# Score blocks and attention output in the fused decoder layer: the order of matmuls and PSUM evacuation by the Vector and Scalar engines

A Trainium2 kernel in raw Bass, reviewed for correctness before it was run.

## The reference

~~~python
import numpy as np
import jax
import jax.numpy as jnp
def _softmax(x, axis=-1):
    return jax.nn.softmax(x, axis=axis)
def _gelu(x):
    return jax.nn.gelu(x, approximate=True)
def _silu(x):
    return jax.nn.silu(x)
def _sigmoid(x):
    return jax.nn.sigmoid(x)
def _layernorm(x, axis=-1, eps=1e-05):
    m = jnp.mean(x, axis=axis, keepdims=True)
    v = jnp.var(x, axis=axis, keepdims=True)
    return (x - m) / jnp.sqrt(v + eps)
def _scatter_add(tgt, idx, src, axis=0):
    return tgt.at[idx].add(src)
def _segment_sum(src, seg, n):
    return jax.ops.segment_sum(src, seg, n)
kernel_name = 'mk_decoder_postln_d1_seqx_r4_f1f54d'
def setup_inputs(seed: int=0):
    np.random.seed(seed)
    _w = jnp.asarray
    def _rec_inputs():
        import jax
        import jax.numpy as jnp
        _rk = jax.random.key(seed)
        x = -0.000125 + 0.9999 * jax.random.normal(jax.random.fold_in(_rk, 1), (2, 512, 1024), jnp.float32)
        _lenS = 512 - jax.random.randint(jax.random.fold_in(_rk, 7), (2,), 0, max(1, 512 // 4) + 1, jnp.int32)
        _lenS2 = 1024 - jax.random.randint(jax.random.fold_in(_rk, 8), (2,), 0, max(1, 1024 // 4) + 1, jnp.int32)
        _ctx_4096P = jax.random.normal(jax.random.fold_in(_rk, 11), (2, 16, 1024), jnp.float32)
        _ctx_4096c = jax.random.dirichlet(jax.random.fold_in(_rk, 511), 0.3 * jnp.ones((16,), jnp.float32), (2, 1024))
        _ctx_4096t = jnp.einsum('bsk,bkd->bsd', _ctx_4096c, _ctx_4096P)
        _ctx_4096t = _ctx_4096t * jax.lax.rsqrt(jnp.mean(jnp.square(_ctx_4096t)) + 1e-12) * 0.953939
        ctx_4096 = -5.72187e-05 + 0.999849 * (_ctx_4096t + 0.3 * jax.random.normal(jax.random.fold_in(_rk, 611), (2, 1024, 1024), jnp.float32))
        return (x, ctx_4096)
    x, ctx_4096 = _rec_inputs()
    def _L0_attn_setup():
        import jax, jax.numpy as jnp
        import numpy as np
        BATCH, SEQ, HIDDEN = (2, 1024, 1024)
        HEADS, HEAD_DIM, BLOCK = (32, 128, 64)
        LAYER_IDX, N_LAYERS = (1, 32)
        EPS = 1e-05
        def _decays():
            base = 1.0 / 2.0 ** (8.0 / HEADS)
            exponent = jnp.arange(HEADS, dtype=jnp.float32) + 1.0
            factor = 1.0 - LAYER_IDX / (N_LAYERS - 1 + 1e-05) + 1e-05
            slope = (base ** exponent * factor)[:, None, None]
            r = jnp.arange(BLOCK, dtype=jnp.float32) + 1.0
            q_decay = jnp.exp(-slope * r[:, None])
            k_decay = jnp.exp(-slope * (BLOCK - r)[:, None])
            diff = r[:, None] - r[None, :]
            diag = slope[None] * diff[None, None]
            diag = jnp.where(diag >= 0, -diag, -jnp.inf)
            diag_decay = jnp.exp(diag)
            block_decay = jnp.exp(-slope * BLOCK)
            return (q_decay, k_decay, diag_decay, block_decay)
        key = jax.random.key(seed)
        ks = jax.random.split(key, 5)
        s = 0.02
        return {'hidden_states': jax.random.normal(ks[0], (BATCH, SEQ, HIDDEN), jnp.float32), 'qkv_w': jax.random.normal(ks[1], (3 * HEADS * HEAD_DIM, HIDDEN), jnp.float32) * s, 'out_w': jax.random.normal(ks[2], (HIDDEN, HEADS * HEAD_DIM), jnp.float32) * s, 'gate_w': jax.random.normal(ks[3], (HEADS * HEAD_DIM, HIDDEN), jnp.float32) * s, 'norm_w': jnp.ones((HEADS * HEAD_DIM,), jnp.float32)}
    _L0_attn_all = _L0_attn_setup()
    _L0_attn_in = {k: v for k, v in _L0_attn_all.items() if k in ('qkv_w', 'out_w', 'gate_w', 'norm_w')}
    del _L0_attn_all
    def _L0_xattn_setup():
        import jax, jax.numpy as jnp
        import numpy as np
        QMIN = 0.0
        QMAX = 255.0
        def fake_quant(x, scale, zp):
            s = scale.reshape(())
            z = zp.reshape(())
            q = jnp.clip(jnp.round(x / s + z), QMIN, QMAX)
            return (q - z) * s
        key = jax.random.key(seed)
        k1, k2 = jax.random.split(key)
        B, M, K, N = (4, 512, 1024, 1024)
        x1 = jax.random.normal(k1, (B, M, K), dtype=jnp.float32)
        x2 = jax.random.normal(k2, (B, K, N), dtype=jnp.float32)
        x1_scale = jnp.full((1,), 8.0 / 255.0, dtype=jnp.float32)
        x1_zp = jnp.full((1,), 128.0, dtype=jnp.float32)
        x2_scale = jnp.full((1,), 8.0 / 255.0, dtype=jnp.float32)
        x2_zp = jnp.full((1,), 128.0, dtype=jnp.float32)
        return {'x1': x1, 'x2': x2, 'x1_scale': x1_scale, 'x1_zp': x1_zp, 'x2_scale': x2_scale, 'x2_zp': x2_zp}
    _L0_xattn_all = _L0_xattn_setup()
    _L0_xattn_in = {k: v for k, v in _L0_xattn_all.items() if k in ('x1_scale', 'x1_zp', 'x2_scale', 'x2_zp')}
    del _L0_xattn_all
    def _L0_ffn_setup():
        import jax, jax.numpy as jnp
        import numpy as np
        B, L, H, Dh, M = (4, 512, 16, 64, 256)
        D = H * Dh
        key = jax.random.key(seed)
        kx, ku, kd, kp = jax.random.split(key, 4)
        x = jax.random.normal(kx, (B, L, D), dtype=jnp.float32)
        up = jax.random.normal(ku, (H, Dh, M), dtype=jnp.float32)
        down = jax.random.normal(kd, (H, M, Dh), dtype=jnp.float32)
        perm = jax.random.permutation(kp, D)
        return {'x': x, 'up': up, 'down': down, 'perm': perm}
    _L0_ffn_all = _L0_ffn_setup()
    _L0_ffn_in = {k: v for k, v in _L0_ffn_all.items() if k in ('up', 'down', 'perm')}
    del _L0_ffn_all
    return {'x': x, 'ctx_4096': ctx_4096, 'L0_attn_qkv_w': _L0_attn_in['qkv_w'], 'L0_attn_out_w': _L0_attn_in['out_w'], 'L0_attn_gate_w': _L0_attn_in['gate_w'], 'L0_attn_norm_w': _L0_attn_in['norm_w'], 'L0_xattn_x1_scale': _L0_xattn_in['x1_scale'], 'L0_xattn_x1_zp': _L0_xattn_in['x1_zp'], 'L0_xattn_x2_scale': _L0_xattn_in['x2_scale'], 'L0_xattn_x2_zp': _L0_xattn_in['x2_zp'], 'L0_ffn_up': _L0_ffn_in['up'], 'L0_ffn_down': _L0_ffn_in['down'], 'L0_ffn_perm': _L0_ffn_in['perm']}
def reference(x, ctx_4096, L0_attn_qkv_w, L0_attn_out_w, L0_attn_gate_w, L0_attn_norm_w, L0_xattn_x1_scale, L0_xattn_x1_zp, L0_xattn_x2_scale, L0_xattn_x2_zp, L0_ffn_up, L0_ffn_down, L0_ffn_perm):
    import jax
    import jax.numpy as jnp
    def _L0_attn_ref(hidden_states, qkv_w, out_w, gate_w, norm_w):
        import jax, jax.numpy as jnp
        import numpy as np
        BATCH, SEQ, HIDDEN = (2, 1024, 1024)
        HEADS, HEAD_DIM, BLOCK = (32, 128, 64)
        LAYER_IDX, N_LAYERS = (1, 32)
        EPS = 1e-05
        def _decays():
            base = 1.0 / 2.0 ** (8.0 / HEADS)
            exponent = jnp.arange(HEADS, dtype=jnp.float32) + 1.0
            factor = 1.0 - LAYER_IDX / (N_LAYERS - 1 + 1e-05) + 1e-05
            slope = (base ** exponent * factor)[:, None, None]
            r = jnp.arange(BLOCK, dtype=jnp.float32) + 1.0
            q_decay = jnp.exp(-slope * r[:, None])
            k_decay = jnp.exp(-slope * (BLOCK - r)[:, None])
            diff = r[:, None] - r[None, :]
            diag = slope[None] * diff[None, None]
            diag = jnp.where(diag >= 0, -diag, -jnp.inf)
            diag_decay = jnp.exp(diag)
            block_decay = jnp.exp(-slope * BLOCK)
            return (q_decay, k_decay, diag_decay, block_decay)
        b, s, _ = hidden_states.shape
        h, d, bs = (HEADS, HEAD_DIM, BLOCK)
        nb = s // bs
        q_decay, k_decay, diag_decay, block_decay = _decays()
        qkv = jax.nn.silu(hidden_states @ qkv_w.T)
        qkv = qkv.reshape(b, s, h, 3, d)
        q = jnp.moveaxis(qkv[:, :, :, 0], 2, 1)
        k = jnp.moveaxis(qkv[:, :, :, 1], 2, 1)
        v = jnp.moveaxis(qkv[:, :, :, 2], 2, 1)
        def to_blocks(x):
            return jnp.moveaxis(x.reshape(b, h, nb, bs, d), 2, 0)
        qb, kb, vb = (to_blocks(q), to_blocks(k), to_blocks(v))
        def step(kv, blk):
            cq, ck, cv = blk
            scores = jnp.einsum('bhnd,bhmd->bhnm', cq, ck) * diag_decay
            intra = jnp.einsum('bhnm,bhmd->bhnd', scores, cv)
            inter = jnp.einsum('bhnd,bhde->bhne', cq * q_decay, kv)
            kv_next = kv * block_decay + jnp.einsum('bhnd,bhne->bhde', ck * k_decay, cv)
            return (kv_next, intra + inter)
        kv0 = jnp.zeros((b, h, d, d), hidden_states.dtype)
        _, out_blocks = jax.lax.scan(step, kv0, (qb, kb, vb))
        attn = jnp.moveaxis(out_blocks, 0, 2)
        attn = attn.reshape(b, h, s, d).transpose(0, 2, 1, 3).reshape(b, s, h * d)
        xf = attn.astype(jnp.float32)
        xf = xf * jax.lax.rsqrt(jnp.mean(xf * xf, axis=-1, keepdims=True) + EPS)
        normed = norm_w * xf.astype(attn.dtype)
        gate = jax.nn.sigmoid(hidden_states @ gate_w.T)
        return gate * normed @ out_w.T
    def _L0_xattn_ref(x1, x2, x1_scale, x1_zp, x2_scale, x2_zp):
        import jax, jax.numpy as jnp
        import numpy as np
        QMIN = 0.0
        QMAX = 255.0
        def fake_quant(x, scale, zp):
            s = scale.reshape(())
            z = zp.reshape(())
            q = jnp.clip(jnp.round(x / s + z), QMIN, QMAX)
            return (q - z) * s
        q1 = fake_quant(x1, x1_scale, x1_zp)
        q2 = fake_quant(x2, x2_scale, x2_zp)
        return jnp.matmul(q1, q2)
    def _L0_ffn_ref(x, up, down, perm):
        import jax, jax.numpy as jnp
        import numpy as np
        B, L, H, Dh, M = (4, 512, 16, 64, 256)
        D = H * Dh
        b, l, Dm = x.shape
        h, d = (up.shape[0], up.shape[1])
        unperm = jnp.argsort(perm)
        t = x.reshape(b * l, Dm)
        t = t[:, perm]
        t = t.reshape(b * l, h, d)
        t = jnp.einsum('bhd,hdm->bhm', t, up)
        t = jax.nn.gelu(t, approximate=False)
        t = jnp.einsum('bhm,hmd->bhd', t, down)
        t = t.reshape(b * l, h * d)
        t = t[:, unperm]
        out = t.reshape(b, l, Dm)
        return out
    x = _layernorm(x + _L0_attn_ref(x, L0_attn_qkv_w, L0_attn_out_w, L0_attn_gate_w, L0_attn_norm_w), axis=-1)
    x = _layernorm(x + _L0_xattn_ref(x, ctx_4096, L0_xattn_x1_scale, L0_xattn_x1_zp, L0_xattn_x2_scale, L0_xattn_x2_zp), axis=-1)
    x = _layernorm(x + _L0_ffn_ref(x, L0_ffn_up, L0_ffn_down, L0_ffn_perm), axis=-1)
    return x
_drawn_inputs = setup_inputs
def setup_inputs(seed=0):
    import zlib
    import numpy as np
    out = dict(_drawn_inputs(seed))
    spreads = {'L0_attn_norm_w': (1.0, 0.2)}
    factors = {}
    for name, (base, spread) in spreads.items():
        noise = np.random.default_rng([zlib.crc32(name.encode()), seed]).standard_normal(out[name].shape)
        drawn = base * np.exp(spread * noise) if base else spread * noise
        out[name] = jnp.asarray(drawn.astype(out[name].dtype))
    for name, factor in factors.items():
        out[name] = (out[name] * factor).astype(out[name].dtype)
    return out
~~~

## The kernel before

This version failed with a data race:

~~~text
PsumBankConflict: PSUM bank conflict (core 0): DVE READ(bank5) and the earlier PE WRITE(bank5) both use PSUM bank 5, partitions 0-31, and nothing orders them: the earlier instruction is PE instruction #276 and engine DVE is only synchronized with PE instructions through #270. Two engines may not access one 2048-byte PSUM bank within the same 32-partition quadrant at the same time, reads included and whether or not their bytes overlap (here partitions 0-127 on PE and 0-127 on DVE): the bank is one single-ported RAM per partition and the hardware does not arbitrate. On trn2 the NEFF runs to completion and NRT reports TRAINIUM_NC_ERROR_TYPE_PSUM_COLLISION (NRT_EXEC_COMPLETED_WITH_ERR, code 1004), a colliding read can return corrupted data and a colliding Activation or DVE write is mostly dropped; measured for every pairing of a PE write, an Activation read or write and a DVE read or write in one block, clean across quadrants and across banks. Order the two with a semaphore wait, or put them on different banks. (neuron-cc's scheduler fences such pairs, in a pass concourse does not run; Tile serializes the accesses to each PSUM bank.)
Prior Instruction I-608 :  PE Matmult out=[dt.float32@bank5_set+384:[[512, 128], [1, 128]]] in=[dt.float16@q_split_set+384:[[1024, 128], [1, 128]], dt.float16@k_split_set+896:[[1024, 128], [1, 128]]] start_tensor_calc=False stop_tensor_calc=True tile_size=(128, 128) tile_position=(0, 0)  update:S[pe_done]++1
[cut]
~~~

~~~python
import concourse.bass as bass
from concourse import mybir
from contextlib import ExitStack
F32 = mybir.dt.float32
F16 = mybir.dt.float16
BF16 = mybir.dt.bfloat16
I32 = mybir.dt.int32
ALU = mybir.AluOpType
ACT = mybir.ActivationFunctionType
P = 128
B, S, D = 2, 512, 1024
KT = D // P
ST = S // P
H, HD = 32, 128
GH = 2
NG = H // GH
CTX = 1024
FH, FD, FM = 16, 64, 256
FP = FH * FD // P
HALF = 512
W_SCALE = 64.0
G_SCALE = 1.0 / 16.0
EPS = 1e-5
Q_MAX = 255.0
Q_MID = 128.0
ROUND = 1.5 * 2.0 ** 23
LAYER_IDX, N_LAYERS = 1, 32
class Event:
    def __init__(self, sem):
        self.sem, self.count = sem, 0
class Stream:
    def __init__(self, engine):
        self.engine, self.met = engine, {}
    def wait(self, *tokens):
        for token in tokens:
            if token is None:
                continue
            event, value = token
            if self.met.get(event, 0) < value:
                self.met[event] = value
                self.engine.wait_ge(event.sem, value)
    def do(self, fn, signal=None, by=1):
        ins = fn(self.engine)
        if signal is None:
            return None
        ins.then_inc(signal.sem, by)
        signal.count += by
        return signal, signal.count
class Banks:
    def __init__(self, banks):
        self.banks, self.free, self.at = banks, [None] * len(banks), 0
    def take(self):
        i, self.at = self.at, (self.at + 1) % len(self.banks)
        return i, self.banks[i], self.free[i]
def decoder_program(nc, x_t, x_n, w_qk, w_v, w_gate, w_out, norm_w, decay, ident, ctx_in, quant, up, down,
                    perm, out_b, scratch_b):
    stack = ExitStack()
    with stack:
        def sb(name, shape, dt):
            return stack.enter_context(nc.sbuf_tensor(name, shape, dt))
        def event(name):
            return Event(stack.enter_context(nc.semaphore(name)))
        stage_x = [sb(f"x_split{b}", [P, 2, KT, S], F16) for b in range(B)]
        x_hl = [t[:, :, :, :] for t in stage_x]
        ctx_q = [t[:, :, :, :].rearrange("p a k n -> p (a k n)").bitcast(BF16)
                  .rearrange("p (k n) -> p k n", k=KT) for t in stage_x]
        acc = [sb(f"acc{b}", [P, ST, D], F32) for b in range(B)]
        x2p = [a[:, :, :].rearrange("p t d -> p (t d)").rearrange("p (k s) -> p k s", k=KT) for a in acc]
        w_head = [sb(f"w_head{i}", [P, 3, 2, KT, P], F16) for i in range(2)]
        w_vg = sb("w_v_group", [P, 2, KT, GH * HD], F16)
        w_og = sb("w_out_group", [P, GH, 2, D], F16)
        NSTAGE = 3
        raw = [sb(f"raw{i}", [P, D], F32) for i in range(NSTAGE)]
        decay_sb = [sb(f"decay{i}", [P, S], F32) for i in range(2)]
        q_hl = sb("q_split", [P, 2, S], F16)
        k_hl = sb("k_split", [P, 2, S], F16)
        v_hl = sb("v_split", [P, B, 2, ST, GH * HD], F16)
        silu32 = [sb(f"silu32_{i}", [P, S], F32) for i in range(3)]
        sig32 = [sb(f"sig32_{i}", [P, S], F32) for i in range(2)]
        gate32 = [sb(f"gate32_{i}", [P, S], F32) for i in range(2)]
        NS = sum(S - P * j for j in range(ST))
        s32 = sb("scores32", [P, NS], F32)
        s_hl = sb("scores_split", [P, 2, NS], F16)
        g32 = sb("gated32", [P, S], F32)
        g_hl = sb("gated_split", [P, GH, B, 2, S], F16)
        sq32 = sb("square32", [P, S], F32)
        ssq = sb("ssq", [P, B, S], F32)
        nw_sb = sb("norm_w_sb", [P, H], F32)
        ident32 = sb("ident32", [P, P], F32)
        ident16 = sb("ident16", [P, P], BF16)
        ones32 = sb("ones32", [P, P], F32)
        ones16 = sb("ones16", [P, P], BF16)
        perm_sb = sb("perm_sb", [P, KT], I32)
        quant_sb = sb("quant_sb", [P, 4], F32)
        qc = sb("quant_consts", [P, 12], F32)
        eps_sb = sb("eps_sb", [P, 2], F32)
        up_hl = sb("up_split", [P, 2, FP, FM], F16)
        down_hl = sb("down_split", [P, 2, FH * 2, FD], F16)
        q1_n = sb("q1_n", [P, D], BF16)
        q1_t = sb("q1_t", [P, KT, P], BF16)
        ctx_row = sb("ctx_row", [P, D], F32)
        stats = sb("stats", [P, 2, 6], F32)
        small = sb("small", [P, 16], F32)
        h32 = [silu32[0], silu32[1]]
        h_hl = [sb(f"h_split{i}", [P, 2, S], F16) for i in range(4)]
        mean_b = gate32[0]
        rstd_b = gate32[1]
        banks = [stack.enter_context(nc.psum_tensor(f"bank{i}", [P, HALF], F32)) for i in range(8)]
        ring = Banks(banks[0:4])
        sring = Banks(banks[4:7])
        av_bank = banks[7]
        raw_in = [event(f"raw_in{i}") for i in range(NSTAGE)]
        decay_in = [event(f"decay_in{i}") for i in range(2)]
        const_in = event("const_in")
        pe = event("pe_done")
        act = event("act_done")
        dve = event("dve_done")
        pool = event("pool_done")
        raw_out = [event(f"raw_out{i}") for i in range(NSTAGE)]
        gathered = event("gathered")
        stored = event("stored")
        SP, PE, AC, DV, PL = (Stream(e) for e in (nc.sync, nc.tensor, nc.scalar, nc.vector, nc.gpsimd))
        raw_free = [None] * NSTAGE
        raw_at = [0]
        def load(src, n=D):
            i = raw_at[0] % NSTAGE
            raw_at[0] += 1
            SP.wait(*(raw_free[i] or ()))
            t = SP.do(lambda e: e.dma_start(raw[i][:, 0:n], src), raw_in[i], 16)
            return i, t
        def split(src, n, scale, hi, lo, ready, dst_free, shape=None):
            view = src if shape is None else shape(src)
            AC.wait(*ready, *dst_free)
            t_hi = AC.do(lambda e: e.activation(hi, view, ACT.Copy, scale=scale), act)
            DV.wait(*ready, t_hi)
            t_lo = DV.do(lambda e: e.scalar_tensor_tensor(out=lo, in0=view, scalar=scale, in1=hi,
                                                          op0=ALU.mult, op1=ALU.subtract), dve)
            return t_hi, t_lo
        def load_split(src, n, scale, hi, lo, dst_free=()):
            i, t = load(src, n)
            t_hi, t_lo = split(raw[i][:, 0:n], n, scale, hi, lo, [t], dst_free)
            raw_free[i] = (t_lo,)
            return t_lo
        for dst, src in ((nw_sb, norm_w), (ident32, ident), (perm_sb, perm), (quant_sb, quant)):
            t_const = SP.do(lambda e, dst=dst, src=src: e.dma_start(dst[:, :], src), const_in, 16)
        DV.do(lambda e: e.memset(ones32[:, :], 1.0), dve)
        DV.do(lambda e: e.memset(ones16[:, :], 1.0), dve)
        DV.do(lambda e: e.memset(eps_sb[:, 0:1], EPS), dve)
        DV.do(lambda e: e.memset(eps_sb[:, 1:2], EPS / (G_SCALE * W_SCALE) ** -2), dve)
        t_ones = DV.do(lambda e: e.memset(ssq[:, :, :], 0.0), dve)
        DV.wait(t_const)
        t_ident = DV.do(lambda e: e.tensor_copy(ident16[:, :], ident32[:, :]), dve)
        (S1, Z1, S2, Z2) = (quant_sb[:, i:i + 1] for i in range(4))
        INV1, INV2, C1, C2, S12, C1S, C2S, KC = (qc[:, i:i + 1] for i in range(8))
        def dchain(fn):
            t = DV.do(fn, dve)
            DV.wait(t)
            return t
        DV.wait(t_ident)
        dchain(lambda e: e.reciprocal(INV1, S1))
        dchain(lambda e: e.reciprocal(INV2, S2))
        dchain(lambda e: e.tensor_scalar(C1, Z1, -1.0, Q_MID, ALU.mult, ALU.add))
        dchain(lambda e: e.tensor_scalar(C2, Z2, -1.0, Q_MID, ALU.mult, ALU.add))
        dchain(lambda e: e.tensor_tensor(S12, S1, S2, ALU.mult))
        dchain(lambda e: e.tensor_tensor(C1S, C1, S12, ALU.mult))
        dchain(lambda e: e.tensor_tensor(C2S, C2, S12, ALU.mult))
        dchain(lambda e: e.tensor_tensor(KC, C1S, C2, ALU.mult))
        t_qc = dchain(lambda e: e.tensor_scalar(KC, KC, float(CTX), None, ALU.mult))
        head_ready, head_free = {}, {0: (), 1: ()}
        v_ready, v_free = {}, []
        o_ready, o_free = {}, []
        decay_ready, decay_free = {}, {0: (), 1: ()}
        def prefetch_head(h):
            slot = h % 2
            wt = w_head[slot]
            tokens = []
            for c, src in ((0, w_qk[h, 0]), (1, w_qk[h, 1]), (2, w_gate[h])):
                hi = wt[:, c, 0].rearrange("p k m -> p (k m)")
                lo = wt[:, c, 1].rearrange("p k m -> p (k m)")
                tokens.append(load_split(src, D, W_SCALE, hi, lo, head_free[slot]))
            head_ready[h] = tokens
            SP.wait(*decay_free[slot])
            decay_ready[h] = SP.do(lambda e: e.dma_start(decay_sb[slot][:, :], decay[h]), decay_in[slot], 16)
        def prefetch_v(g):
            half = KT // 2
            tokens = []
            for i in range(2):
                src = w_v[g, :, i * half * GH * HD:(i + 1) * half * GH * HD]
                hi = w_vg[:, 0, i * half:(i + 1) * half].rearrange("p k m -> p (k m)")
                lo = w_vg[:, 1, i * half:(i + 1) * half].rearrange("p k m -> p (k m)")
                tokens.append(load_split(src, D, W_SCALE, hi, lo, v_free))
            v_ready[g] = tokens
        def prefetch_o(g):
            o_ready[g] = [load_split(w_out[g * GH + i], D, W_SCALE, w_og[:, i, 0, :], w_og[:, i, 1, :], o_free)
                          for i in range(GH)]
        def three(out, pairs, signal=True):
            n = 3 * len(pairs)
            m = 0
            for (a_hi, a_lo), (b_hi, b_lo) in pairs:
                for a, b_ in ((a_hi, b_hi), (a_hi, b_lo), (a_lo, b_hi)):
                    m += 1
                    t = PE.do(lambda e, a=a, b_=b_, m=m: e.matmul(out, a, b_, start=m == 1, stop=m == n),
                              pe if (m == n and signal) else None)
            return t
        silu_at = [0]
        sig_at = [0]
        silu_free = [(), (), ()]
        sig_free = [(), ()]
        def silu_split(bank, t_mm, n, hi, lo, dst_free, shape=lambda a: a):
            si, gi = silu_at[0] % 3, sig_at[0] % 2
            silu_at[0] += 1
            sig_at[0] += 1
            s_, g_ = silu32[si][:, 0:n], sig32[gi][:, 0:n]
            AC.wait(t_mm, *sig_free[gi])
            t_sig = AC.do(lambda e: e.activation(g_, bank[:, 0:n], ACT.Sigmoid, scale=1.0 / W_SCALE), act)
            DV.wait(t_mm, t_sig, *silu_free[si])
            t_s = DV.do(lambda e: e.scalar_tensor_tensor(out=s_, in0=bank[:, 0:n], scalar=1.0 / W_SCALE, in1=g_,
                                                         op0=ALU.mult, op1=ALU.mult), dve)
            sig_free[gi] = (t_s,)
            AC.wait(t_s, *dst_free)
            t_hi = AC.do(lambda e: e.activation(hi, shape(s_), ACT.Copy), act)
            DV.wait(t_hi)
            t_lo = DV.do(lambda e: e.tensor_tensor(lo, shape(s_), hi, ALU.subtract), dve)
            silu_free[si] = (t_lo,)
            return t_s, (t_hi, t_lo)
        x_ready = []
        def load_x():
            for k in range(KT):
                i, t = load(x_t[:, k, :])
                toks = []
                for b in range(B):
                    _, t_lo = split(raw[i][:, b * S:(b + 1) * S], S, 1.0, x_hl[b][:, 0, k], x_hl[b][:, 1, k], [t], ())
                    toks.append(t_lo)
                raw_free[i] = (toks[-1],)
                x_ready.append(toks)
        state = {"q": (), "k": (), "qk_free": (), "gate": {}, "gate_free": [(), ()], "v": {}, "v_free": (),
                 "s": (), "s32_free": (), "s_free": (), "g": {}, "g_free": (), "sq": (), "ssq": t_ones, "acc": {},
                 "g32_free": (), "sq_free": ()}
        av_free = []
        x_last_read = [None, None]
        def project(h, b, c):
            i, bank, free = ring.take()
            PE.wait(free, *head_ready[h])
            PE.wait(x_ready[-1][b])
            wt = w_head[h % 2]
            t = three(bank[:, :], [((wt[:, c, 0, k], wt[:, c, 1, k]), (x_hl[b][:, 0, k], x_hl[b][:, 1, k]))
                                   for k in range(KT)])
            if c == 2:
                slot = (h * B + b) % 2
                g_ = gate32[slot]
                AC.wait(t, *state["gate_free"][slot])
                t_g = AC.do(lambda e: e.activation(g_[:, :], bank[:, :], ACT.Sigmoid, scale=1.0 / W_SCALE), act)
                state["gate"][(h, b)] = (slot, t_g)
                ring.free[i] = t_g
                head_free[h % 2] = (t,)
                x_last_read[b] = t
            else:
                dst = (q_hl, k_hl)[c]
                t_free, ready = silu_split(bank, t, S, dst[:, 0], dst[:, 1], state["qk_free"])
                ring.free[i] = t_free
                state["qk"[c]] = ready
        def project_v(g):
            for b in range(B):
                for s in range(ST):
                    i, bank, free = ring.take()
                    PE.wait(free, *v_ready[g])
                    PE.wait(x_ready[-1][b])
                    cols = slice(s * P, (s + 1) * P)
                    t = three(bank[:, 0:GH * HD],
                              [((x_hl[b][:, 0, k, cols], x_hl[b][:, 1, k, cols]), (w_vg[:, 0, k], w_vg[:, 1, k]))
                               for k in range(KT)])
                    t_free, ready = silu_split(bank, t, GH * HD, v_hl[:, b, 0, s], v_hl[:, b, 1, s], state["v_free"])
                    ring.free[i] = t_free
                    state["v"][(g, b)] = ready
            v_free[:] = [t]
        offs = [sum(S - P * i for i in range(j)) for j in range(ST)]
        def scores(h, b):
            ia, bank_a, free_a = sring.take()
            ib, bank_b, free_b = sring.take()
            ic, bank_c, free_c = sring.take()
            PE.wait(free_a, free_b, free_c, *state["q"], *state["k"])
            places = {0: bank_a[:, 0:S], 1: bank_b[:, 0:S - P], 2: bank_c[:, 0:S - 2 * P], 3: bank_b[:, S - P:S]}
            slot = h % 2
            t_last = None
            for j in (0, 1, 2, 3):
                n = S - P * j
                cols, keys = slice(j * P, S), slice(j * P, (j + 1) * P)
                out = places[j]
                t = three(out, [((k_hl[:, 0, keys], k_hl[:, 1, keys]), (q_hl[:, 0, cols], q_hl[:, 1, cols]))])
                DV.wait(t, decay_ready[h], *state["s32_free"])
                t_last = DV.do(lambda e, out=out, n=n, j=j: e.tensor_tensor(s32[:, offs[j]:offs[j] + n], out,
                                                                           decay_sb[slot][:, 0:n], ALU.mult), dve)
            state["qk_free"] = (t,)
            sring.free[ia] = sring.free[ib] = sring.free[ic] = t_last
            decay_free[slot] = (t_last,)
            AC.wait(t_last, *state["s_free"])
            t_hi = AC.do(lambda e: e.activation(s_hl[:, 0, :], s32[:, :], ACT.Copy), act)
            DV.wait(t_hi)
            t_lo = DV.do(lambda e: e.tensor_tensor(s_hl[:, 1, :], s32[:, :], s_hl[:, 0, :], ALU.subtract), dve)
            state["s32_free"] = (t_lo,)
            state["s"] = (t_hi, t_lo)
        def attend(h, b):
            g, hh = h // GH, h % GH
            PE.wait(*av_free, *state["s"], *state["v"][(g, b)])
            out = av_bank
            n_mm = 3 * ST
            m = 0
            for j in range(ST):
                n = S - P * j
                cols = slice(hh * HD, (hh + 1) * HD)
                vh, vl = v_hl[:, b, 0, j, cols], v_hl[:, b, 1, j, cols]
                sh, sl = s_hl[:, 0, offs[j]:offs[j] + n], s_hl[:, 1, offs[j]:offs[j] + n]
                for a, b_ in ((vh, sh), (vh, sl), (vl, sh)):
                    m += 1
                    t = PE.do(lambda e, a=a, b_=b_, m=m, j=j: e.matmul(out[:, j * P:S], a, b_, start=m == 1,
                                                                       stop=m == n_mm), pe if m == n_mm else None)
            state["s_free"] = (t,)
            state["v_free"] = (t,)
            slot, t_gate = state["gate"].pop((h, b))
            AC.wait(t, *state["sq_free"])
            t_sq = AC.do(lambda e: e.activation(sq32[:, :], out[:, :], ACT.Square), act)
            DV.wait(t, t_gate, *state["g32_free"])
            t_g = DV.do(lambda e: e.scalar_tensor_tensor(out=g32[:, :], in0=out[:, :], scalar=nw_sb[:, h:h + 1],
                                                         in1=gate32[slot][:, :], op0=ALU.mult, op1=ALU.mult), dve)
            state["gate_free"][slot] = (t_g,)
            av_free[:] = [t_sq, t_g]
            DV.wait(t_sq, state["ssq"])
            t_ssq = DV.do(lambda e: e.tensor_tensor(ssq[:, b], ssq[:, b], sq32[:, :], ALU.add), dve)
            state["ssq"] = t_ssq
            state["sq_free"] = (t_ssq,)
            ready = split(g32[:, :], S, G_SCALE, g_hl[:, hh, b, 0], g_hl[:, hh, b, 1], [t_g], state["g_free"])
            state["g32_free"] = (ready[1],)
            state["g"][(h, b)] = ready
        def out_product(g, b):
            ready = [t for i in range(GH) for t in state["g"].pop((g * GH + i, b))]
            for s in range(ST):
                for half in range(2):
                    i, bank, free = ring.take()
                    PE.wait(free, *o_ready[g], *ready)
                    cols, outs = slice(s * P, (s + 1) * P), slice(half * HALF, (half + 1) * HALF)
                    t = three(bank[:, :], [((g_hl[:, a, b, 0, cols], g_hl[:, a, b, 1, cols]),
                                            (w_og[:, a, 0, outs], w_og[:, a, 1, outs])) for a in range(GH)])
                    dst = acc[b][:, s, outs]
                    DV.wait(t)
                    if g == 0:
                        t_acc = DV.do(lambda e, dst=dst, bank=bank: e.tensor_copy(dst, bank[:, :]), dve)
                    else:
                        DV.wait(state["acc"][(b, s, half)])
                        t_acc = DV.do(lambda e, dst=dst, bank=bank: e.tensor_tensor(dst, dst, bank[:, :], ALU.add), dve)
                    state["acc"][(b, s, half)] = t_acc
                    ring.free[i] = t_acc
            state["g_free"] = (t,)
            o_free[:] = [t]
        def load_ffn_weights():
            up_ready = []
            for i in range(2):
                n = FP * FM // 2
                sl = slice(i * n, (i + 1) * n)
                hi = up_hl[:, 0].rearrange("p a m -> p (a m)")[:, sl]
                lo = up_hl[:, 1].rearrange("p a m -> p (a m)")[:, sl]
                up_ready.append(load_split(up[:, sl], n, 1.0, hi, lo))
                n = FH * 2 * FD // 2
                sl = slice(i * n, (i + 1) * n)
                hi = down_hl[:, 0].rearrange("p a m -> p (a m)")[:, sl]
                lo = down_hl[:, 1].rearrange("p a m -> p (a m)")[:, sl]
                up_ready.append(load_split(down[:, sl], n, 1.0, hi, lo))
            return up_ready
        def quantise(dst, src, inv, zero, ready, dst_free):
            DV.wait(*ready)
            t = DV.do(lambda e: e.tensor_scalar(src, src, inv, zero, ALU.mult, ALU.add), dve)
            DV.wait(t)
            t = DV.do(lambda e: e.tensor_scalar(src, src, 0.0, Q_MAX, ALU.max, ALU.min), dve)
            DV.wait(t, *dst_free)
            return DV.do(lambda e: e.tensor_scalar(dst, src, ROUND, ROUND + Q_MID, ALU.add, ALU.subtract), dve)
        ctx_ready = {}
        row_free = [()]
        def quantise_ctx(b):
            toks = []
            for k in range(KT):
                i, t = load(ctx_in[b, k])
                t_q = quantise(ctx_q[b][:, k, :], raw[i][:, :], INV2, Z2, [t, t_qc], [x_last_read[b]])
                raw_free[i] = (t_q,)
                toks.append(t_q)
            ctx_ready[b] = toks[-1]
            for half in range(2):
                outs = slice(half * HALF, (half + 1) * HALF)
                i, bank, free = ring.take()
                PE.wait(free, t_ident, toks[-1])
                for k in range(KT):
                    t = PE.do(lambda e, k=k, bank=bank, outs=outs: e.matmul(
                        bank[:, :], ones16[:, :], ctx_q[b][:, k, outs], start=k == 0, stop=k == KT - 1),
                        pe if k == KT - 1 else None)
                DV.wait(t, *row_free[0])
                t_row = DV.do(lambda e, bank=bank, outs=outs: e.tensor_scalar(
                    ctx_row[:, outs], bank[:, :], C1S, KC, ALU.mult, ALU.add), dve)
                ring.free[i] = t_row
            state["ctx_row"] = t_row
        def norm_tile(x_, ready):
            DV.wait(*ready)
            for i in range(2):
                t = DV.do(lambda e, i=i: e.bn_stats(out=stats[:, i, :], in_=x_[:, i * HALF:(i + 1) * HALF]), dve)
            DV.wait(t)
            t = DV.do(lambda e: e.bn_aggr(out=small[:, 0:2], in_=stats[:, :, :]), dve)
            AC.wait(t)
            t = AC.do(lambda e: e.activation(small[:, 2:3], small[:, 1:2], ACT.Sqrt, bias=eps_sb[:, 0:1]), act)
            DV.wait(t)
            t = DV.do(lambda e: e.reciprocal(small[:, 3:4], small[:, 2:3]), dve)
            DV.wait(t)
            return DV.do(lambda e: e.tensor_scalar(x_, x_, small[:, 0:1], small[:, 3:4], ALU.subtract, ALU.mult), dve)
        q1_free = [()]
        q1t_free = [()]
        def rows_tail(b, s):
            x_ = acc[b][:, s, :]
            i, bank, free = ring.take()
            PE.wait(free, state["ssq"], t_ones)
            t = PE.do(lambda e: e.matmul(bank[:, 0:1], ssq[:, b, s * P:(s + 1) * P], ones32[:, 0:1],
                                         start=True, stop=True), pe)
            up_ = (G_SCALE * W_SCALE) ** 2
            AC.wait(t)
            t_r = AC.do(lambda e: e.activation(small[:, 4:5], bank[:, 0:1], ACT.Sqrt, bias=eps_sb[:, 1:2],
                                               scale=up_ / (H * HD)), act)
            ring.free[i] = t_r
            DV.wait(t_r)
            t = DV.do(lambda e: e.reciprocal(small[:, 5:6], small[:, 4:5]), dve)
            i, t_x = load(x_n[b, s])
            DV.wait(t, t_x, state["acc"][(b, s, 0)], state["acc"][(b, s, 1)])
            t = DV.do(lambda e: e.scalar_tensor_tensor(out=x_, in0=x_, scalar=small[:, 5:6], in1=raw[i][:, :],
                                                       op0=ALU.mult, op1=ALU.add), dve)
            t1 = norm_tile(x_, [t])
            DV.wait(t1)
            t = DV.do(lambda e: e.tensor_scalar(raw[i][:, :], x_, INV1, Z1, ALU.mult, ALU.add), dve)
            DV.wait(t)
            t = DV.do(lambda e: e.tensor_scalar(raw[i][:, :], raw[i][:, :], 0.0, Q_MAX, ALU.max, ALU.min), dve)
            DV.wait(t, *q1_free[0])
            t_q = DV.do(lambda e: e.tensor_scalar(q1_n[:, :], raw[i][:, :], ROUND, ROUND + Q_MID,
                                                  ALU.add, ALU.subtract), dve)
            raw_free[i] = (t_q,)
            i, bank_t, free = ring.take()
            PE.wait(free, t_q, t_ident)
            for k in range(KT):
                t = PE.do(lambda e, k=k: e.transpose(bank_t[:, :].bitcast(BF16)[:, k * P:(k + 1) * P],
                                                     q1_n[:, k * P:(k + 1) * P], ident16[:, :]),
                          pe if k == KT - 1 else None)
            q1_free[0] = (t,)
            AC.wait(t, *q1t_free[0])
            t_q1t = AC.do(lambda e: e.activation(q1_t[:, :, :].rearrange("p k s -> p (k s)"),
                                                 bank_t[:, :].bitcast(BF16), ACT.Copy), act)
            ring.free[i] = t_q1t
            ih = []
            for half in range(2):
                outs = slice(half * HALF, (half + 1) * HALF)
                i, bank, free = ring.take()
                PE.wait(free, t_q1t, ctx_ready[b])
                for k in range(KT):
                    t_mm = PE.do(lambda e, k=k, bank=bank, outs=outs: e.matmul(
                        bank[:, :], q1_t[:, k, :], ctx_q[b][:, k, outs], start=k == 0, stop=k == KT - 1),
                        pe if k == KT - 1 else None)
                ih.append((i, bank, t_mm, outs))
            i, bank_r, free = ring.take()
            PE.wait(free)
            for k in range(KT):
                t = PE.do(lambda e, k=k: e.matmul(bank_r[:, 0:1], q1_t[:, k, :], ones16[:, 0:1], start=k == 0,
                                                  stop=k == KT - 1), pe if k == KT - 1 else None)
            q1t_free[0] = (t,)
            DV.wait(t)
            t = DV.do(lambda e: e.tensor_scalar(small[:, 6:7], bank_r[:, 0:1], C2S, None, ALU.mult), dve)
            ring.free[i] = t
            DV.wait(t, state["ctx_row"])
            t = DV.do(lambda e: e.scalar_tensor_tensor(out=x_, in0=x_, scalar=small[:, 6:7], in1=ctx_row[:, :],
                                                       op0=ALU.add, op1=ALU.add), dve)
            row_free[0] = (t,)
            DV.wait(t)
            for i, bank, t_mm, outs in ih:
                DV.wait(t_mm)
                t = DV.do(lambda e, bank=bank, outs=outs: e.scalar_tensor_tensor(
                    out=x_[:, outs], in0=bank[:, :], scalar=S12, in1=x_[:, outs], op0=ALU.mult, op1=ALU.add), dve)
                ring.free[i] = t
            t2 = norm_tile(x_, [t])
            slot = raw_at[0] % NSTAGE
            raw_at[0] += 1
            for half in range(2):
                i, bank, free = ring.take()
                PE.wait(free, t2)
                for k in range(4):
                    t = PE.do(lambda e, k=k, bank=bank, half=half: e.transpose(
                        bank[:, k * P:(k + 1) * P], x_[:, (half * 4 + k) * P:(half * 4 + k + 1) * P], ident32[:, :]),
                        pe if k == 3 else None)
                AC.wait(t, *(raw_free[slot] or ()))
                t_c = AC.do(lambda e, bank=bank, half=half: e.activation(
                    raw[slot][:, half * HALF:(half + 1) * HALF], bank[:, :], ACT.Copy), act)
                ring.free[i] = t_c
            SP.wait(t_c)
            t_s = SP.do(lambda e: e.dma_start(
                scratch_b[b].rearrange("(k p) s -> p k s", p=P)[:, :, s * P:(s + 1) * P],
                raw[slot][:, :].rearrange("p (k s) -> p k s", k=KT)), raw_out[slot], 16)
            raw_free[slot] = (t_s,)
            return t_s, t
        def ffn_tail(b, t_scratch, t_x2_read, ffn_ready):
            xp = x2p[b]
            PL.wait(*t_scratch, t_const, t_x2_read)
            for k in range(KT):
                t_g = PL.do(lambda e, k=k: e.indirect_dma_start(
                    xp[:, k, :], None, scratch_b[b], bass.IndirectOffsetOnAxis(ap=perm_sb[:, k:k + 1], axis=0)),
                    gathered, 16)
            ready = []
            for k in range(KT):
                ready.append(split(xp[:, k, :], S, 1.0, x_hl[b][:, 0, k], x_hl[b][:, 1, k], [t_g], [ctx_done[0]]))
            h_at = [0]
            h_free = [()] * 4
            h32_free = [(), ()]
            hs = {}
            def up_pair(p):
                PE.wait(*ready[p], *ffn_ready)
                got = []
                for mc in range(2):
                    two = [ring.take() for _ in range(2)]
                    PE.wait(two[0][2], two[1][2])
                    for n, (wi, xi) in enumerate(((0, 0), (0, 1), (1, 0))):
                        for a in range(2):
                            rows = slice(a * FD, (a + 1) * FD)
                            t = PE.do(lambda e, n=n, wi=wi, xi=xi, rows=rows, bank=two[a][1], mc=mc: e.matmul(
                                bank[:, :], up_hl[rows, wi, p, mc * P:(mc + 1) * P], x_hl[b][rows, xi, p, :],
                                start=n == 0, stop=n == 2), pe if n == 2 else None)
                    got += [(a, mc, two[a]) for a in range(2)]
                for a, mc, (i, bank, _) in got:
                    slot, s2 = h_at[0] % 4, h_at[0] % 2
                    h_at[0] += 1
                    AC.wait(t, *h32_free[s2], *h_free[slot])
                    t32 = AC.do(lambda e, bank=bank, s2=s2: e.activation(h32[s2][:, :], bank[:, :], ACT.Gelu), act)
                    t_hi = AC.do(lambda e, bank=bank, slot=slot: e.activation(h_hl[slot][:, 0, :], bank[:, :], ACT.Gelu), act)
                    ring.free[i] = t_hi
                    DV.wait(t_hi)
                    t_lo = DV.do(lambda e, s2=s2, slot=slot: e.tensor_tensor(h_hl[slot][:, 1, :], h32[s2][:, :],
                                                                            h_hl[slot][:, 0, :], ALU.subtract), dve)
                    h32_free[s2] = (t_lo,)
                    hs[(p, a, mc)] = (slot, t_lo)
            sums = {}
            def down_pair(p):
                i, bank, free = sring.take()
                PE.wait(free)
                for mc in range(2):
                    for a in range(2):
                        slot, t_h = hs.pop((p, a, mc))
                        PE.wait(t_h)
                        for n, (wi, hi_) in enumerate(((0, 0), (0, 1), (1, 0))):
                            t = PE.do(lambda e, a=a, mc=mc, n=n, wi=wi, hi_=hi_, slot=slot, bank=bank: e.matmul(
                                bank[a * FD:(a + 1) * FD, :], down_hl[:, wi, (2 * p + a) * 2 + mc, :],
                                h_hl[slot][:, hi_, :], start=mc == 0 and n == 0, stop=mc == 1 and n == 2),
                                pe if n == 2 else None)
                        h_free[slot] = (t,)
                DV.wait(t)
                t = DV.do(lambda e: e.tensor_tensor(xp[:, p, :], bank[:, :], xp[:, p, :], ALU.add), dve)
                sring.free[i] = t
                sums[p] = t
            for p in range(FP):
                up_pair(p)
                down_pair(p)
            def column_sum(tile, tokens):
                i, bank, free = sring.take()
                PE.wait(free)
                for p in range(FP):
                    PE.wait(tokens[p])
                    t = PE.do(lambda e, p=p: e.matmul(bank[:, :], ones32[:, :], tile(p), start=p == 0,
                                                      stop=p == FP - 1), pe if p == FP - 1 else None)
                return i, bank, t
            i, bank, t = column_sum(lambda p: xp[:, p, :], [sums[p] for p in range(FP)])
            AC.wait(t, *state["gate_free"][0])
            t_mean = AC.do(lambda e: e.activation(mean_b[:, :], bank[:, :], ACT.Copy, scale=1.0 / D), act)
            sring.free[i] = t_mean
            centred = []
            for p in range(FP):
                DV.wait(t_mean)
                centred.append(DV.do(lambda e, p=p: e.tensor_tensor(xp[:, p, :], xp[:, p, :], mean_b[:, :],
                                                                    ALU.subtract), dve))
            sq = x_hl[b].rearrange("p a k s -> p (a k s)").bitcast(F32).rearrange("p (k s) -> p k s", k=KT)
            squares = []
            for p in range(FP):
                AC.wait(centred[p], *([pe_last_up[0]] if pe_last_up else []))
                squares.append(AC.do(lambda e, p=p: e.activation(sq[:, p, :], xp[:, p, :], ACT.Square), act))
            i, bank, t = column_sum(lambda p: sq[:, p, :], squares)
            AC.wait(t, *state["gate_free"][1])
            t_sd = AC.do(lambda e: e.activation(rstd_b[:, :], bank[:, :], ACT.Sqrt, bias=eps_sb[:, 0:1],
                                                scale=1.0 / D), act)
            sring.free[i] = t_sd
            DV.wait(t_sd)
            t_rs = DV.do(lambda e: e.reciprocal(rstd_b[:, :], rstd_b[:, :]), dve)
            DV.wait(t_rs)
            for p in range(FP):
                t = DV.do(lambda e, p=p: e.tensor_tensor(xp[:, p, :], xp[:, p, :], rstd_b[:, :], ALU.mult), dve)
                PL.wait(t)
                t_st = PL.do(lambda e, p=p: e.indirect_dma_start(
                    out_b[b], bass.IndirectOffsetOnAxis(ap=perm_sb[:, p:p + 1], axis=0), xp[:, p, :], None),
                    stored, 16)
            state["gate_free"] = [(t,), (t,)]
            return t_st
        pe_last_up = []
        ctx_done = [None]
        load_x()
        prefetch_v(0)
        prefetch_head(0)
        units = []
        for g in range(NG):
            a = [(g, h, b) for h in (g * GH, g * GH + 1) for b in range(B)]
            if g == NG - 1:
                a = [(g, h, b) for b in range(B) for h in (g * GH, g * GH + 1)]
            units += a
        last = None
        project_v(0)
        pending_out = []
        for n, (g, h, b) in enumerate(units):
            idx = n % (GH * B)
            project(h, b, 0)
            project(h, b, 1)
            if idx == 0:
                prefetch_head(g * GH + 1)
            if idx == 2 and g + 1 < NG:
                prefetch_head((g + 1) * GH)
            if last is not None:
                attend(last[1], last[2])
            if idx == 0 and g > 0:
                project_v(g)
            project(h, b, 2)
            scores(h, b)
            if idx == 0 and g > 0:
                out_product(g - 1, 0)
                out_product(g - 1, 1)
            if idx == 1:
                prefetch_o(g)
            if idx == 3 and g + 1 < NG:
                prefetch_v(g + 1)
            last = (g, h, b)
        attend(last[1], last[2])
        for b in range(B):
            out_product(NG - 1, b)
        ffn_ready = load_ffn_weights()
        for b in range(B):
            quantise_ctx(b)
            t_scratch = []
            for s in range(ST):
                t_s, t_x2 = rows_tail(b, s)
                t_scratch.append(t_s)
            ctx_done[0] = t_x2
            t_all = ffn_tail(b, t_scratch, t_x2, ffn_ready)
        PL.wait(t_all)
def kernel(x, ctx_4096, L0_attn_qkv_w, L0_attn_out_w, L0_attn_gate_w, L0_attn_norm_w, L0_xattn_x1_scale,
           L0_xattn_x1_zp, L0_xattn_x2_scale, L0_xattn_x2_zp, L0_ffn_up, L0_ffn_down, L0_ffn_perm):
    import numpy as np
    import concourse.bacc as bacc
    from concourse.bass_utils import run_bass_kernel_spmd
    def rows(a):
        return np.ascontiguousarray(a)
    x = np.asarray(x)
    xf = x.reshape(B * S, D)
    qkv = np.asarray(L0_attn_qkv_w).reshape(H, 3, HD, KT, P)
    slope = (2.0 ** (-8.0 / H * (np.arange(H) + 1.0))) * (1.0 - LAYER_IDX / (N_LAYERS - 1 + 1e-5) + 1e-5)
    dist = np.arange(S)[None, :] - np.arange(P)[:, None]
    decay = np.where(dist >= 0, np.exp(-slope[:, None, None] * np.maximum(dist, 0)), 0.0).astype(np.float32)
    data = {
        "x_t": rows(xf.T.reshape(KT, P, B * S).transpose(1, 0, 2)),
        "x_n": rows(xf.reshape(B, ST, P, D)),
        "w_qk": rows(qkv[:, 0:2].transpose(0, 1, 4, 3, 2).reshape(H, 2, P, KT * HD)),
        "w_v": rows(qkv[:, 2].reshape(NG, GH, HD, KT, P).transpose(0, 4, 3, 1, 2).reshape(NG, P, KT * GH * HD)),
        "w_gate": rows(np.asarray(L0_attn_gate_w).reshape(H, HD, KT, P).transpose(0, 3, 2, 1).reshape(H, P, KT * HD)),
        "w_out": rows(np.asarray(L0_attn_out_w).T.reshape(H, HD, D)),
        "norm_w": rows(np.asarray(L0_attn_norm_w).reshape(H, HD).T),
        "decay": decay,
        "ident": np.eye(P, dtype=np.float32),
        "ctx_in": rows(np.asarray(ctx_4096).reshape(B, KT, P, D)),
        "quant": rows(np.broadcast_to(np.concatenate([np.asarray(a).reshape(1) for a in (
            L0_xattn_x1_scale, L0_xattn_x1_zp, L0_xattn_x2_scale, L0_xattn_x2_zp)])[None, :], (P, 4))),
        "up": rows(np.asarray(L0_ffn_up).reshape(FP, P, FM).transpose(1, 0, 2).reshape(P, FP * FM)),
        "down": rows(np.asarray(L0_ffn_down).reshape(FH, 2, P, FD).transpose(2, 0, 1, 3).reshape(P, FH * 2 * FD)),
        "perm": rows(np.asarray(L0_ffn_perm).reshape(KT, P).T),
    }
    nc = bacc.Bacc("TRN2", target_bir_lowering=False, num_devices=1)
    args = [nc.dram_tensor(n, a.shape, mybir.dt.from_np(a.dtype), kind="ExternalInput").ap() for n, a in data.items()]
    outs = [nc.dram_tensor(f"out_t{b}", (D, S), F32, kind="ExternalOutput").ap() for b in range(B)]
    scratch = [nc.dram_tensor(f"x2_t{b}", (D, S), F32, kind="Internal").ap() for b in range(B)]
    decoder_program(nc, *args, outs, scratch)
    r = run_bass_kernel_spmd(nc, [data], core_ids=[0])
    return np.stack([r.results[0][f"out_t{b}"].T for b in range(B)])
~~~

## The change

The kernel runs a decoder layer (decayed linear attention, quantised cross product, permuted per-head FFN, three layer norms) in raw Bass with hand-placed semaphores. This change regroups the four causal score blocks by PSUM bank. Blocks 1 and 3 share `bank_b`, so both are multiplied before either is drained through the decay multiply. In `attend`, the Vector engine's gating read of `av_bank` now follows the Scalar engine's Square, and the bank's release token becomes the gating instruction alone.

~~~diff
--- before.py
+++ after.py
@@ -281,16 +281,17 @@
             PE.wait(free_a, free_b, free_c, *state["q"], *state["k"])
             places = {0: bank_a[:, 0:S], 1: bank_b[:, 0:S - P], 2: bank_c[:, 0:S - 2 * P], 3: bank_b[:, S - P:S]}
             slot = h % 2
             t_last = None
-            for j in (0, 1, 2, 3):
-                n = S - P * j
-                cols, keys = slice(j * P, S), slice(j * P, (j + 1) * P)
-                out = places[j]
-                t = three(out, [((k_hl[:, 0, keys], k_hl[:, 1, keys]), (q_hl[:, 0, cols], q_hl[:, 1, cols]))])
+            for group in ((0,), (1, 3), (2,)):
+                for j in group:
+                    cols, keys = slice(j * P, S), slice(j * P, (j + 1) * P)
+                    t = three(places[j], [((k_hl[:, 0, keys], k_hl[:, 1, keys]), (q_hl[:, 0, cols], q_hl[:, 1, cols]))])
                 DV.wait(t, decay_ready[h], *state["s32_free"])
-                t_last = DV.do(lambda e, out=out, n=n, j=j: e.tensor_tensor(s32[:, offs[j]:offs[j] + n], out,
-                                                                           decay_sb[slot][:, 0:n], ALU.mult), dve)
+                for j in group:
+                    n = S - P * j
+                    t_last = DV.do(lambda e: e.tensor_tensor(s32[:, offs[j]:offs[j] + n], places[j],
+                                                             decay_sb[slot][:, 0:n], ALU.mult), dve)
             state["qk_free"] = (t,)
             sring.free[ia] = sring.free[ib] = sring.free[ic] = t_last
             decay_free[slot] = (t_last,)
             AC.wait(t_last, *state["s_free"])
@@ -318,13 +319,13 @@
             state["v_free"] = (t,)
             slot, t_gate = state["gate"].pop((h, b))
             AC.wait(t, *state["sq_free"])
             t_sq = AC.do(lambda e: e.activation(sq32[:, :], out[:, :], ACT.Square), act)
-            DV.wait(t, t_gate, *state["g32_free"])
+            DV.wait(t_sq, t_gate, *state["g32_free"])
             t_g = DV.do(lambda e: e.scalar_tensor_tensor(out=g32[:, :], in0=out[:, :], scalar=nw_sb[:, h:h + 1],
                                                          in1=gate32[slot][:, :], op0=ALU.mult, op1=ALU.mult), dve)
             state["gate_free"][slot] = (t_g,)
-            av_free[:] = [t_sq, t_g]
+            av_free[:] = [t_g]
             DV.wait(t_sq, state["ssq"])
             t_ssq = DV.do(lambda e: e.tensor_tensor(ssq[:, b], ssq[:, b], sq32[:, :], ALU.add), dve)
             state["ssq"] = t_ssq
             state["sq_free"] = (t_ssq,)
~~~

## The check

The check is the build for the chip, then a run in the instruction-level simulator with its race detector on. The run must end, and the outputs must be finite and agree with the reference within bounds. The ways it can end:

A. it passes
B. a data race: two accesses to the same memory (SBUF, PSUM or DRAM) that nothing orders, a PSUM bank conflict among them
C. a semaphore race: a wait that different increments can meet, or an increment or clear that is not ordered with a wait and can change what the wait sees
D. deadlock or hang: instructions wait on each other for ever, whether the build finds the cycle, the simulator stops, or the run times out
E. NaN or inf turns up in an output or on the way
F. wrong values: finite, but they differ from the reference by more than the check allows
G. a read of memory that was never written or still holds another tile's data, or an access out of bounds
H. the build refuses the kernel: no space, an operand or instruction that the hardware rules do not allow, or a check of the builder such as low-precision accumulation
I. the chip stops the program with an error

## The review, before the run

The earlier run stopped at PE #276. Eight V tiles of 24 matmuls, three projections of 24 and 12 score matmuls make exactly 276, so it died in the first `scores` call. Everything after that point needs reading afresh.

**Score banks.** The groups are `((0,), (1, 3), (2,))`. PE fills `bank_a`, DVE waits for that token and reads. PE then writes `bank_b[:, 0:384]` and `bank_b[:, 384:512]`, and `t` is block 3's last matmul, so `DV.wait(t, ...)` covers both before either read. `bank_c` follows the same pattern. Reuse is guarded by `PE.wait(free_a, free_b, free_c, ...)`, with all three set to the final DVE token, and DVE increments in order.

Block 3's `start` clears the written-bits of `bank_b` after block 1 has stopped. The Trainium skill's PSUM page says only bits are cleared and the data stays readable, so block 1 survives.

The new lambdas capture `j` and `n` late, but `Stream.do` calls them at once. The widths 512, 384, 256 and 128 match `offs` and `decay_sb[slot][:, 0:n]`.

**`av_bank`.** PE signals `t`, AC squares, `DV.wait(t_sq, ...)` then reads, and PE waits for `av_free = [t_g]`. Because `t_g` comes after `t_sq`, that one token covers both readers. DVE's dependence on PE is carried through AC.

**Other two-reader banks.** In `silu_split` DVE waits for `t_sig` and the bank is freed by `t_s`. Both Gelu reads are on AC and `t_hi` is the later one. All other banks have a single reader.

**Ring depth.** `rows_tail` takes seven banks from four. Takes 5, 6 and 7 reuse takes 1, 2 and 3, whose free tokens are already set. `up_pair` takes exactly four.

**SBUF reuse.**
- `raw`: `raw_free` is a DVE token taken after AC's read, or the store's `raw_out` token.
- `w_head` and `decay_sb`: each prefetch is emitted after the last `project(.., 2)` and `scores` of that slot, in the reordered last group too.
- `q_hl`, `k_hl`, `s_hl`, `v_hl` and `g_hl`: AC waits for the PE release before writing hi, and DVE's lo waits for AC.
- `gate32`: the slot equals `b`, and `attend(last)` always precedes the next gate projection.
- `ctx_q` over `x_hl`: waits for `x_last_read[b]`, and the way back waits for `ctx_done[0]`.
- `sq` over `x_hl`: `pe_last_up` stays empty, but `centred[p]` follows `t_mean`, which follows a PE sum issued after every up matmul.
- `acc` as `x2p`: PL waits for all four stores and the last transpose.
- `h_free` restarts for batch 1, but AC waits for a later PE token first.

**Semaphores.** Each engine counts on its own. `const_in` is met only at its full 64, `gathered` at 128 and 256, `stored` at 256. A staging semaphore has one DMA in flight. Every wait names a token already emitted, so program order is a valid schedule and there is no cycle.

**Same-engine reads after writes.** The constant chain, `norm_tile`, `quantise`, `ssq` and the in-place `reciprocal` each carry a wait.

**PE tiling.** Up matmuls use two row halves into different banks. Down matmuls use partitions 0–63 and 64–127 of one bank, and each half's `start` touches only its own quadrants.

**Numerics.** `acc` is scaled by 4, and the Sqrt uses 16/4096 and 16·EPS, which agrees. The rounding constant gives half-to-even, and q−128 is exact in bf16. The decay by distance equals the reference's blocked recurrence. The permuted residual and the scatter through `perm` match `unperm`. The hi/lo products leave errors far below one quantisation step, so flips are rare.

**Build.** No allocation changed, about 206 KiB per partition, and the earlier version got as far as the simulator.

**Least trusted.** The eight scatters `out_b[b], bass.IndirectOffsetOnAxis(...)` have no wait between them. Their rows are disjoint because `perm` is a permutation, but a detector that took the whole tensor as the destination would see overlapping writes. The earlier run never reached this code.

A 0.79, B 0.09, C 0.02, D 0.01, E 0.01, F 0.04, G 0.01, H 0.02, I 0.01

Forecast: A

## The result

The version passed the check.

## Why

**The shared score bank.** The earlier message places the fault. Eight V tiles of 24 matmuls make 192, three projections of 24 make 72, and the first `scores` call adds 12, so PE #276 is that call's last matmul.

In the old order blocks 0, 1, 2 and 3 took #265–267, #268–270, #271–273 and #274–276. DVE was synchronised only through #270, so nothing ordered its read of block 1 from bank 5 against PE's write of block 3 into the same bank.

The new loop `for group in ((0,), (1, 3), (2,))` issues both blocks before `DV.wait(t, decay_ready[h], *state["s32_free"])`. Here `t` is block 3's token, so both writes are finished before either read. Waiting on block 1's token instead would have restored the conflict.

**The written-bits of `bank_b`.** Block 3's `start` clears the bits of the whole bank, but block 1's three matmuls are already complete. The Trainium skill's PSUM page says the clear leaves the data readable. Interleaving the two blocks' matmuls would have made block 1's next one overwrite its partial sum.

**Next use of the three banks.** PE waits on `free_a, free_b, free_c`, all set to the last DVE token. DVE's count rises in order, so that token covers the reads of all three banks. `state["qk_free"] = (t,)` now holds block 2's token, which is again the last matmul issued.

**`av_bank`.** In the old code AC's Square and DVE's gating read both waited on PE's `t`, and no other wait ordered one against the other. The conflict message counts reads against reads. `DV.wait(t_sq, t_gate, *state["g32_free"])` now orders them and also carries PE's completion through AC. For the same reason `av_free[:] = [t_g]` is enough. Without the `t_sq` wait that shorter list alone would not cover the Square, though the next `attend` also waits on `state["s"]`, whose AC token comes after the Square. The old `attend` code's own failure is not run, because the earlier run stopped first.

**Late-bound lambdas.** The new lambda reads `j` and `n` when it is called. `ins = fn(self.engine)` calls it at once, so each drain sees its own block. Storing the lambdas for later would have drained one block repeatedly.

**The tail.** The earlier run did not reach it, so only this pass speaks for it.
- `rows_tail` takes seven banks from a ring of four, and takes 5 to 7 reuse banks whose release tokens are already set.
- Down matmuls write partitions 0–63 and 64–127 of one bank, so each half's `start` touches only its own quadrants.
- The eight scatters of one batch through `perm_sb` wait on DVE but not on each other's completion. Their rows are disjoint because `perm` is a permutation.

**Not settled.** The pass gives no error margin and no time. It does not show whether the detector compared the scatters row by row or did not compare them at all. Neither half of the change has been run without the other.

## On a chip

The pass leaves open how many values cross a rounding boundary in the quantiser. The Trainium skill's ScalarE page measures Sqrt up to 58 ULP off on [1,2) and gives Sigmoid a budget of 40. No run shown reports the distance to the bounds, and nothing shown is a run on a chip.

## The review in hindsight

The review was right. Two steps decided it: counting 192, 72 and 12 matmuls to place PE #276 in the first `scores` call, and following `t` through the group `(1, 3)` to see that one wait covers both writers of `bank_b`. It also looked for every other bank with two readers, which is the right search after a bank conflict, and closed `silu_split` and the Gelu pair.

It treated the code past the earlier stop as unproven and read the tail afresh. Its least trusted place, the unordered scatters, did no harm in the run.

Its list of reused buffers has a gap: `h32 = [silu32[0], silu32[1]]`, and `mean_b` and `rstd_b` laid over `gate32`. Lines do cover them. `AC.wait(t, *state["gate_free"][0])` and its twin guard the norm buffers, and `state["gate_free"] = [(t,), (t,)]` renews the tokens for the second batch. AC reaches the first Gelu only after waiting on DVE tokens later than the last use of `silu32`.

## What to carry to other kernels

When two results share one PSUM bank within the same 32-partition quadrant, order every matmul into it against another engine's read of any part, as here by finishing all the matmuls first and taking the wait from the last writer; disjoint columns give no protection. Two engines that only read one bank within the same 32-partition quadrant need an order as well. If the later reader waits for the earlier one's completion, its token covers both; check that no other access to the bank is left out before releasing on it. After a run that stopped at its first conflict, count where it stopped and search everything beyond that point for the same pattern.
